# Start-up of the GpSimd queue in the attention block: initialisation of the constant key rows and of the padded value tiles

A Trainium2 kernel in raw Bass, reviewed for correctness before it was run.

## The reference

~~~python
import numpy as np
import jax
import jax.numpy as jnp
def _softmax(x, axis=-1):
    return jax.nn.softmax(x, axis=axis)
def _gelu(x):
    return jax.nn.gelu(x, approximate=True)
def _silu(x):
    return jax.nn.silu(x)
def _sigmoid(x):
    return jax.nn.sigmoid(x)
def _layernorm(x, axis=-1, eps=1e-05):
    m = jnp.mean(x, axis=axis, keepdims=True)
    v = jnp.var(x, axis=axis, keepdims=True)
    return (x - m) / jnp.sqrt(v + eps)
def _scatter_add(tgt, idx, src, axis=0):
    return tgt.at[idx].add(src)
def _segment_sum(src, seg, n):
    return jax.ops.segment_sum(src, seg, n)
kernel_name = 'mk_flamingo_gated_d1_seqx_r4_95a286'
def setup_inputs(seed: int=0):
    np.random.seed(seed)
    _w = jnp.asarray
    def _rec_inputs():
        import jax
        import jax.numpy as jnp
        _rk = jax.random.key(seed)
        x = 7.22e-05 + 1 * jax.random.normal(jax.random.fold_in(_rk, 1), (8, 512, 256), jnp.float32)
        _lenS = 512 - jax.random.randint(jax.random.fold_in(_rk, 7), (8,), 0, max(1, 512 // 4) + 1, jnp.int32)
        _lenS2 = 512 - jax.random.randint(jax.random.fold_in(_rk, 8), (8,), 0, max(1, 512 // 4) + 1, jnp.int32)
        _ctx_1024P = jax.random.normal(jax.random.fold_in(_rk, 11), (8, 16, 256), jnp.float32)
        _ctx_1024c = jax.random.dirichlet(jax.random.fold_in(_rk, 511), 0.3 * jnp.ones((16,), jnp.float32), (8, 512))
        _ctx_1024t = jnp.einsum('bsk,bkd->bsd', _ctx_1024c, _ctx_1024P)
        _ctx_1024t = _ctx_1024t * jax.lax.rsqrt(jnp.mean(jnp.square(_ctx_1024t)) + 1e-12) * 0.953939
        ctx_1024 = 4.13588e-05 + 0.999923 * (_ctx_1024t + 0.3 * jax.random.normal(jax.random.fold_in(_rk, 611), (8, 512, 256), jnp.float32))
        _g = jax.random.normal(jax.random.fold_in(_rk, 9001), (2, 1), jnp.float32)
        _g = jnp.sign(_g) * jnp.maximum(jnp.abs(_g), 1.0) + (_g == 0) * 1.0
        g_xattn = _g[0]
        g_ffn = _g[1]
        return (x, ctx_1024, g_xattn, g_ffn)
    x, ctx_1024, g_xattn, g_ffn = _rec_inputs()
    def _L0_xattn_setup():
        import jax, jax.numpy as jnp
        import numpy as np
        D_MODEL = 256
        NUM_HEADS = 16
        HEAD_DIM = D_MODEL // NUM_HEADS
        MAX_SEQ = 128
        def rope_tables(seq_len, dim):
            inv_freq = 1.0 / 10000.0 ** (jnp.arange(0, dim, 2, dtype=jnp.float32) / dim)
            t = jnp.arange(seq_len, dtype=jnp.float32)
            freqs = jnp.einsum('i,j->ij', t, inv_freq)
            emb = jnp.concatenate([freqs, freqs], axis=-1)
            return (jnp.cos(emb), jnp.sin(emb))
        def rotate_half(x):
            x1, x2 = jnp.split(x, 2, axis=-1)
            return jnp.concatenate([-x2, x1], axis=-1)
        key = jax.random.key(seed)
        ks = jax.random.split(key, 12)
        B, S, D = (16, 128, D_MODEL)
        s = 1.0 / np.sqrt(D)
        inp = {'query': jax.random.normal(ks[0], (B, S, D), jnp.float32), 'key': jax.random.normal(ks[1], (B, S, D), jnp.float32), 'value': jax.random.normal(ks[2], (B, S, D), jnp.float32), 'Wq': jax.random.normal(ks[3], (D, D), jnp.float32) * s, 'bq': jnp.zeros((D,), jnp.float32), 'Wk': jax.random.normal(ks[4], (D, D), jnp.float32) * s, 'bk': jnp.zeros((D,), jnp.float32), 'Wv': jax.random.normal(ks[5], (D, D), jnp.float32) * s, 'bv': jnp.zeros((D,), jnp.float32), 'Wo': jax.random.normal(ks[6], (D, D), jnp.float32) * s, 'bo': jnp.zeros((D,), jnp.float32)}
        return inp
    _L0_xattn_all = _L0_xattn_setup()
    _L0_xattn_in = {k: v for k, v in _L0_xattn_all.items() if k in ('Wq', 'bq', 'Wk', 'bk', 'Wv', 'bv', 'Wo', 'bo')}
    del _L0_xattn_all
    def _L0_ffn_setup():
        import jax, jax.numpy as jnp
        import numpy as np
        QMAX = 127.0
        def _ste_round(v):
            return v + jax.lax.stop_gradient(jnp.round(v) - v)
        def _act_fake_quant(x, clip_factor):
            scale = jax.nn.sigmoid(clip_factor) * jnp.max(jnp.abs(x)) / QMAX
            return jnp.clip(_ste_round(x / scale), -QMAX - 1.0, QMAX) * scale
        def _weight_fake_quant(w):
            scale = jnp.max(jnp.abs(w), axis=1, keepdims=True) / QMAX
            return jnp.clip(_ste_round(w / scale), -QMAX - 1.0, QMAX) * scale
        key = jax.random.key(seed)
        k1, k2, k3, k4 = jax.random.split(key, 4)
        B, S, H, I = (8, 2048, 256, 704)
        return {'x': jax.random.normal(k1, (B, S, H), dtype=jnp.float32), 'clip_x': jnp.full((1,), 4.0, dtype=jnp.float32), 'clip_down': jnp.full((1,), 4.0, dtype=jnp.float32), 'w_gate': jax.random.normal(k2, (I, H), dtype=jnp.float32) * 0.02, 'w_up': jax.random.normal(k3, (I, H), dtype=jnp.float32) * 0.02, 'w_down': jax.random.normal(k4, (H, I), dtype=jnp.float32) * 0.02}
    _L0_ffn_all = _L0_ffn_setup()
    _L0_ffn_in = {k: v for k, v in _L0_ffn_all.items() if k in ('clip_x', 'clip_down', 'w_gate', 'w_up', 'w_down')}
    del _L0_ffn_all
    return {'x': x, 'ctx_1024': ctx_1024, 'g_xattn': g_xattn, 'g_ffn': g_ffn, 'L0_xattn_Wq': _L0_xattn_in['Wq'], 'L0_xattn_bq': _L0_xattn_in['bq'], 'L0_xattn_Wk': _L0_xattn_in['Wk'], 'L0_xattn_bk': _L0_xattn_in['bk'], 'L0_xattn_Wv': _L0_xattn_in['Wv'], 'L0_xattn_bv': _L0_xattn_in['bv'], 'L0_xattn_Wo': _L0_xattn_in['Wo'], 'L0_xattn_bo': _L0_xattn_in['bo'], 'L0_ffn_clip_x': _L0_ffn_in['clip_x'], 'L0_ffn_clip_down': _L0_ffn_in['clip_down'], 'L0_ffn_w_gate': _L0_ffn_in['w_gate'], 'L0_ffn_w_up': _L0_ffn_in['w_up'], 'L0_ffn_w_down': _L0_ffn_in['w_down']}
def reference(x, ctx_1024, g_xattn, g_ffn, L0_xattn_Wq, L0_xattn_bq, L0_xattn_Wk, L0_xattn_bk, L0_xattn_Wv, L0_xattn_bv, L0_xattn_Wo, L0_xattn_bo, L0_ffn_clip_x, L0_ffn_clip_down, L0_ffn_w_gate, L0_ffn_w_up, L0_ffn_w_down):
    import jax
    import jax.numpy as jnp
    def _L0_xattn_ref(query, key, value, Wq, bq, Wk, bk, Wv, bv, Wo, bo):
        import jax, jax.numpy as jnp
        import numpy as np
        D_MODEL = 256
        NUM_HEADS = 16
        HEAD_DIM = D_MODEL // NUM_HEADS
        MAX_SEQ = 128
        def rope_tables(seq_len, dim):
            inv_freq = 1.0 / 10000.0 ** (jnp.arange(0, dim, 2, dtype=jnp.float32) / dim)
            t = jnp.arange(seq_len, dtype=jnp.float32)
            freqs = jnp.einsum('i,j->ij', t, inv_freq)
            emb = jnp.concatenate([freqs, freqs], axis=-1)
            return (jnp.cos(emb), jnp.sin(emb))
        def rotate_half(x):
            x1, x2 = jnp.split(x, 2, axis=-1)
            return jnp.concatenate([-x2, x1], axis=-1)
        B, S, D = query.shape
        H, Hd = (NUM_HEADS, HEAD_DIM)
        scale = Hd ** (-0.5)
        def proj(x, W, b):
            y = jnp.einsum('bsd,ed->bse', x, W) + b
            return y.reshape(B, S, H, Hd).transpose(0, 2, 1, 3)
        q = proj(query, Wq, bq)
        k = proj(key, Wk, bk)
        v = proj(value, Wv, bv)
        cos, sin = rope_tables(S, Hd)
        cos = cos[None, None]
        sin = sin[None, None]
        q = q * cos + rotate_half(q) * sin
        k = k * cos + rotate_half(k) * sin
        attn = jnp.einsum('bhqd,bhkd->bhqk', q, k) * scale
        attn_w = jax.nn.softmax(attn, axis=-1)
        out = jnp.einsum('bhqk,bhkd->bhqd', attn_w, v)
        out = out.transpose(0, 2, 1, 3).reshape(B, S, D)
        out = jnp.einsum('bsd,ed->bse', out, Wo) + bo
        return out
    def _L0_ffn_ref(x, clip_x, clip_down, w_gate, w_up, w_down):
        import jax, jax.numpy as jnp
        import numpy as np
        QMAX = 127.0
        def _ste_round(v):
            return v + jax.lax.stop_gradient(jnp.round(v) - v)
        def _act_fake_quant(x, clip_factor):
            scale = jax.nn.sigmoid(clip_factor) * jnp.max(jnp.abs(x)) / QMAX
            return jnp.clip(_ste_round(x / scale), -QMAX - 1.0, QMAX) * scale
        def _weight_fake_quant(w):
            scale = jnp.max(jnp.abs(w), axis=1, keepdims=True) / QMAX
            return jnp.clip(_ste_round(w / scale), -QMAX - 1.0, QMAX) * scale
        xq = _act_fake_quant(x, clip_x[0])
        gate = jnp.einsum('bsh,ih->bsi', xq, _weight_fake_quant(w_gate))
        up = jnp.einsum('bsh,ih->bsi', xq, _weight_fake_quant(w_up))
        h = _act_fake_quant(jax.nn.silu(gate) * up, clip_down[0])
        return jnp.einsum('bsi,hi->bsh', h, _weight_fake_quant(w_down))
    x = x + jnp.tanh(g_xattn[0]) * _L0_xattn_ref(_layernorm(x, axis=-1), ctx_1024, ctx_1024, L0_xattn_Wq, L0_xattn_bq, L0_xattn_Wk, L0_xattn_bk, L0_xattn_Wv, L0_xattn_bv, L0_xattn_Wo, L0_xattn_bo)
    x = x + jnp.tanh(g_ffn[0]) * _L0_ffn_ref(_layernorm(x, axis=-1), L0_ffn_clip_x, L0_ffn_clip_down, L0_ffn_w_gate, L0_ffn_w_up, L0_ffn_w_down)
    return x
_drawn_inputs = setup_inputs
def setup_inputs(seed=0):
    import zlib
    import numpy as np
    out = dict(_drawn_inputs(seed))
    spreads = {'L0_xattn_bq': (0.0, 0.673),
     'L0_xattn_bk': (0.0, 0.8),
     'L0_xattn_bv': (0.0, 0.1),
     'L0_xattn_bo': (0.0, 0.1)}
    factors = {}
    for name, (base, spread) in spreads.items():
        noise = np.random.default_rng([zlib.crc32(name.encode()), seed]).standard_normal(out[name].shape)
        drawn = base * np.exp(spread * noise) if base else spread * noise
        out[name] = jnp.asarray(drawn.astype(out[name].dtype))
    for name, factor in factors.items():
        out[name] = (out[name] * factor).astype(out[name].dtype)
    return out
~~~

## The kernel before

This version failed with a data race:

~~~text
RaceCondition: Serialization hazard (Pool instruction with Q7 core 0 writing SBUF partitions 96-111 then Pool instruction with Q7 core 6 writing SBUF partitions 96-111): the earlier instruction is Pool instruction #82 and engine Pool is only synchronized with Pool instructions through #78 when the current instruction issues; two Q7 cores both reading, or both writing, the same 16 SBUF partitions at the same time can corrupt data and hang the Pool engine (seen on trn2 hardware). Make the Pool engine wait for the earlier instruction's completion before it issues the current one.
Earlier instruction:
I-3770 :  PL Memset out=[dt.bfloat16@k6_3_set+196608:[[2048, 2], [1, 2048]]] mode=Const constant=16256  update:S[ones_ready]++1
Current instruction:
I-3771 :  PL Memset out=[dt.float32@v_u0_set+16:[[512, 128], [32, 16], [1, 16]]] mode=Const constant=0  update:S[v_blank]++1
~~~

Parts that the change does not touch are left out, as marked.

~~~python
from contextlib import ExitStack
import numpy as np
import concourse.bass as bass
from concourse import mybir
F32 = mybir.dt.float32
BF16 = mybir.dt.bfloat16
ALU = mybir.AluOpType
ACT = mybir.ActivationFunctionType
AX = mybir.AxisListType
B, S, D = 8, 512, 256
H, HD = 16, 16
INNER = 704
P = 128
NT = B * S // P
TPB = S // P
KC = D // P
HPU = 4
UPB = H // HPU
NU = B * UPB
TERMS_Q = (0, 0, 0, 1, 1, 2)
TERMS_K = (0, 1, 2, 0, 1, 0)
NTERM = len(TERMS_Q)
ROWS = NTERM * HD
MROWS = 2
EPS = 1e-5
QMAX = 127.0
MAGIC = 12582912.0
SCALE = HD ** -0.5
NI = INNER // P
REST = INNER - NI * P
NIC = NI + 1
PAIRS = NT // 8
SLOTS = 2 * NI + 1
DMA = 16
# ... lines 35 to 47 left out
def build(nc, a, scratch, out_dram):
    top = ExitStack()
    with top:
        def sb(stack, name, shape, dt=F32):
            return stack.enter_context(nc.sbuf_tensor(name, shape, dt))
        def ps(stack, name, shape, dt=F32):
            return stack.enter_context(nc.psum_tensor(name, shape, dt))
        def sem(name):
            return top.enter_context(nc.semaphore(name))
        X = sb(top, "X", [P, NT, D])
# ... lines 58 to 108 left out
        V = sb(mid, "V", [P, NT, D])
# ... lines 110 to 151 left out
        with nc.Block() as block:
# ... lines 153 to 183 left out
            @block.gpsimd
            def _(pool):
                nc.gpsimd.memset(b_raw[:], 0.0).then_inc(b_zero, 1)
                nc.gpsimd.memset(ident[:], 0.0).then_inc(ident_ready, 1)
                nc.gpsimd.memset(identb[:], 0.0).then_inc(ident_ready, 1)
                nc.gpsimd.memset(onesf[:], 1.0).then_inc(ident_ready, 1)
                nc.gpsimd.memset(onesb[:], 1.0).then_inc(ident_ready, 1)
                pool.wait_ge(ident_ready, 4)
                for m in (ident, identb):
                    nc.gpsimd.affine_select(out=m[:], in_=m[:], compare_op=ALU.not_equal, fill=1.0, base=0,
                                            pattern=[[-1, P]], channel_multiplier=1).then_inc(ident_ready, 1)
                ln1_gpsimd(pool)
            @block.vector
            def _(dve):
# ... lines 198 to 246 left out
        NSTORE = 3 * DMA
# ... lines 248 to 258 left out
        with nc.Block() as block:
# ... lines 260 to 396 left out
            @block.gpsimd
            def _(pool):
                def step(T, i, tail):
                    if behind(T, 1) and tail < 2:
                        q = (i - 1) % 2
                        pool.wait_ge(rot_ready, T)
                        if behind(T, 3):
                            pool.wait_ge(qkT_ready, T - 2)
                        nc.gpsimd.tensor_tensor(qk[q][:], rc[q][:], rs[q][:], ALU.add).then_inc(roped, 1)
                    if behind(T, 2):
                        j = (i - 2) % TPB
                        pool.wait_ge(mid_ready, T - 1)
                        nc.gpsimd.tensor_tensor(parts[j // 2][2][:, :, (j % 2) * P:(j % 2 + 1) * P], r1[i % 2][:],
                                                parts[j // 2][1][:, :, (j % 2) * P:(j % 2 + 1) * P], ALU.subtract).then_inc(lo_ready, 1)
                def body(b):
                    for i in range(TPB):
                        step(TPB * b + i, i, 0)
                over_batches(pool, body, B, False)
                step(NT, 0, 1)
                step(NT + 1, 1, 2)
# ... lines 417 to 437 left out
        NLOAD = 2 * NTERM * DMA
        ones_ready = sem("ones_ready")
        st_ready = sem("st_ready")
        exp_done = sem("exp_done")
# ... lines 442 to 458 left out
        ORDER = [[("MAX", 0), ("OUT", 0)],
# ... lines 460 to 462 left out
        FLAT = [f for g in ORDER for f in g]
        FIRST = [f for f in FLAT if f[0] == "MAX" or (f[0] == "OUT" and f[1] > 0)]
        TAIL = ["OUT", "AT0", "AT1", "WO0", "WO1"]
# ... lines 466 to 475 left out
        with nc.Block() as block:
# ... lines 477 to 503 left out
            def _(pe):
# ... lines 505 to 542 left out
                        pe.wait_ge(attn_ready, u - 1)
                    elif g == 0 or is_first(b):
                        max_taken(b, g)
                    elif g == 1:
                        pe.wait_ge(attnT_ready, 2 * b)
                    else:
                        pe.wait_ge(x1_ready, 2 * (b - 1) + g - 1)
                    pe.wait_ge(oT_ready, u)
                    for t in range(TPB):
                        last = nc.tensor.transpose(misc_ps[:, t * P:(t + 1) * P], oT[:, t * P:(t + 1) * P], ident[:])
                    last.then_inc(misc_ready, 1)
                def attn_transpose(b, hf):
                    if hf:
                        pe.wait_ge(attnT_ready, 2 * (b - 1) + 1)
                    elif not is_tail(b):
                        max_taken(b, 1)
                    pe.wait_ge(attn_ready, UPB * b)
                    for t in range(2):
                        for c in range(KC):
                            at = (2 * t + c) * P
                            last = nc.tensor.transpose(misc_ps[:, at:at + P], attn[:, 2 * hf + t, c * P:(c + 1) * P], ident[:])
                    last.then_inc(misc_ready, 1)
                def project(b, hf):
                    pe.wait_ge(attnT_ready, 2 * b)
                    if is_tail(b):
                        wait_if(pe, x1_ready, 2 * (b - 1) + hf)
                    elif is_last(b) and hf:
                        pe.wait_ge(attn_ready, UPB * b + 2)
                    else:
                        max_taken(b, 2 + hf)
                    for t in range(2):
                        for c in range(KC):
                            last = nc.tensor.matmul(misc_ps[:, t * D:(t + 1) * D], attnT[:, hf, t, c, :], woT[:, c, :],
                                                    start=(c == 0), stop=(c == KC - 1), skip_group_check=True)
                    last.then_inc(misc_ready, 1)
                def body(b):
                    for g in range(UPB):
                        u = UPB * b + g
                        mb, mg = (b, g + 2) if g < 2 else (b + 1, g - 2)
                        ahead = not (is_last(b) and g >= 2)
                        if ahead:
                            pe.wait_ge(unit_in[mg], NLOAD * (mb + 1))
                        pe.wait_ge(mrow_in[g], MROWS * DMA * (b + 1))
                        for kt in range(TPB):
                            for pair in range(2):
                                scores(b, g, kt, pair)
                                if ahead:
                                    for qt in (2 * pair, 2 * pair + 1):
                                        query_scores(mb, mg, kt, qt)
                                if pair == 0 and kt == 1 and not is_first(b):
                                    if g == 1:
                                        attn_transpose(b, 0)
                                    if g >= 2:
                                        project(b, g - 2)
                            if kt == 0:
                                if not (is_first(b) and g == 0):
                                    weigh(*((b, g - 1) if g else (b - 1, 3)), 3)
                                if not (is_last(b) and g == 3):
                                    max_transpose(b, g, u + 1)
                            else:
                                weigh(b, g, kt - 1)
                            if kt == 1 and g == 1 and not is_first(b):
                                attn_transpose(b, 1)
                            if kt == 2 and not (is_first(b) and g == 0):
                                out_transpose(b, g)
                pe.wait_ge(ones_ready, 1)
                for g in range(2):
                    pe.wait_ge(unit_in[g], NLOAD)
                    for h in range(HPU):
                        for qt in range(TPB):
                            query_scores(0, g, h, qt)
                    if g == 0:
                        max_transpose(None, 1, 0)
                over_batches(pe, body, B, True)
                weigh(B - 1, 3, 3)
                out_transpose(B, 0)
                for hf in range(2):
                    attn_transpose(B, hf)
                for hf in range(2):
                    project(B, hf)
            @block.scalar
            def _(act):
                def exps(b, g, kt):
                    s = TPB * (UPB * b + g) + kt
                    for pair in range(2):
                        act.wait_ge(st_ready, 2 * s + pair + 1)
                        if pair == 0 and not (is_first(b) and g == 0 and kt < 2):
                            act.wait_ge(pv_done, s - 1)
                        nc.scalar.activation(prob[kt % 2][:, 2 * pair:2 * pair + 2, :], st_ps[pair][:], ACT.Exp, scale=SCALE).then_inc(exp_done, 1)
                def max_high(kind_fill, g):
                    act.wait_ge(misc_ready, kind_fill + 1)
                    nc.scalar.activation(mhi[(g + 1) % 2][:], misc_ps[0:HPU * TPB, 0:P], ACT.Copy).then_inc(mhi_ready, 1)
                def take_out(b, g):
                    u = UPB * b + g
                    act.wait_ge(pv_done, TPB * u)
                    if not (is_first(b) and g <= 1):
                        act.wait_ge(misc_ready, fill_before_out(b, g) + 1)
                    nc.scalar.activation(oT[:], pv_ps[:], ACT.Copy).then_inc(oT_ready, 1)
                def fill_before_out(b, g):
                    if is_tail(b):
                        return fill("OUT", B - 1, 3)
                    if g:
                        return fill("OUT", b, g - 1)
                    return fill("OUT", b - 1, 3)
                def take_attn(b, hf):
                    act.wait_ge(misc_ready, fill(f"AT{hf}", b, 1) + 1)
                    nc.scalar.activation(attnT[:, hf].rearrange("p t c q -> p (t c q)"), misc_ps[:], ACT.Copy).then_inc(attnT_ready, 1)
                def body(b):
                    for g in range(UPB):
                        for kt in range(TPB):
                            exps(b, g, kt)
                            if kt == 0:
                                if not (is_first(b) and g == 0):
                                    take_out(b, g)
                                if not (is_last(b) and g == 3):
                                    max_high(fill("MAX", b, g), g)
                            if kt == 1 and g == 1 and not is_first(b):
                                take_attn(b, 0)
                                take_attn(b, 1)
                max_high(0, 1)
                over_batches(act, body, B, True)
                take_out(B, 0)
                for hf in range(2):
                    take_attn(B, hf)
            @block.vector
            def _(dve):
                def maxima(b, g, h, qts):
                    for qt in qts:
                        n = 16 * (UPB * b + g) + 4 * h + qt
                        dve.wait_ge(mx_ready, n + 1)
                        nc.vector.tensor_reduce(negm[g % 2][:, h * TPB + qt:h * TPB + qt + 1], mx_ps[qt % 2][:], op=ALU.max,
                                                axis=AX.X, negate=True).then_inc(mx_read, 1)
                def max_low(n, g):
                    dve.wait_ge(mhi_ready, n + 1)
                    nc.vector.tensor_tensor(mlo[(g + 1) % 2][:], misc_ps[0:HPU * TPB, 0:P], mhi[(g + 1) % 2][:], ALU.subtract)\
                        .then_inc(mlo_ready, 1)
                def normalise(b, g):
                    u = UPB * b + g
                    dve.wait_ge(misc_ready, fill("OUT", b, g) + 1)
                    src = misc_ps[:].rearrange("p (t h e) -> p t h e", t=TPB, h=HPU)
                    nc.vector.reciprocal(recip[:], src[:, :, :, HD]).then_inc(recip_ready, 1)
                    dve.wait_ge(recip_ready, u)
                    og = (g - 1) % UPB
                    dst = attn[:, :, og * HPU * HD:(og + 1) * HPU * HD].rearrange("p t (h d) -> p t h d", d=HD)
                    nc.vector.tensor_tensor(dst, src[:, :, :, 0:HD], recip[:].unsqueeze(3).broadcast_to([P, TPB, HPU, HD]), ALU.mult)\
                        .then_inc(attn_ready, 1)
                def residual(b, hf):
                    dve.wait_ge(misc_ready, fill(f"WO{hf}", b, 2 + hf) + 1)
                    dve.wait_ge(xb_ready, b)
                    xt = X[:, bass.ds(TPB * (b - 1) + 2 * hf, 2), :]
                    nc.vector.tensor_tensor(xt, misc_ps[:].rearrange("p (t d) -> p t d", t=2), xt, ALU.add).then_inc(x1_ready, 1)
                def x1_statistics(b, hf):
                    dve.wait_ge(x1_ready, 2 * (b - 1) + hf + 1)
                    for t in range(2):
                        T = TPB * (b - 1) + 2 * hf + t
                        nc.vector.bn_stats(stats[:, bass.ds(T, 1), :].rearrange("p o s -> p (o s)"),
                                           X[:, bass.ds(T, 1), :].rearrange("p o d -> p (o d)")).then_inc(x1_stats, 1)
                def body(b):
                    for g in range(UPB):
                        mb, mg = (b, g + 2) if g < 2 else (b + 1, g - 2)
                        ahead = not (is_last(b) and g >= 2)
                        for kt in range(TPB):
                            if ahead:
                                maxima(mb, mg, kt, (0, 1))
                            if kt == 1 and not (is_last(b) and g == 3):
                                max_low(UPB * b + g + 1, g)
                            if kt == 3 and not (is_first(b) and g == 0):
                                normalise(b, g)
                            if kt == 2 and g >= 2 and not is_first(b):
                                residual(b, g - 2)
                            if ahead:
                                maxima(mb, mg, kt, (2, 3))
                            if kt == 3 and g >= 2 and not is_first(b):
                                x1_statistics(b, g - 2)
                for i in range(NIC):
                    nc.vector.tensor_reduce(wmax[:, i:i + 1], wg[:, i, :], op=ALU.max, axis=AX.X, apply_absolute_value=True)
                    nc.vector.tensor_reduce(wmax[:, NIC + i:NIC + i + 1], wu[:, i, :], op=ALU.max, axis=AX.X, apply_absolute_value=True)
                for c in range(KC):
                    last = nc.vector.tensor_reduce(wmax[:, 2 * NIC + c:2 * NIC + c + 1], wd[:, c, 0:INNER], op=ALU.max, axis=AX.X,
                                                   apply_absolute_value=True)
                last.then_inc(w_step, 1)
                dve.wait_ge(w_step, 1)
                nc.vector.tensor_scalar(wscale[:], wmax[:], 1.0 / QMAX, None, ALU.mult).then_inc(w_step, 1)
                dve.wait_ge(w_step, 2)
                nc.vector.reciprocal(winv[:], wscale[:]).then_inc(w_scaled, 1)
                for g in range(2):
                    for h in range(HPU):
                        maxima(0, g, h, range(TPB))
                    if g == 0:
                        max_low(0, 1)
                over_batches(dve, body, B, True)
                normalise(B, 0)
                for hf in range(2):
                    residual(B, hf)
                    x1_statistics(B, hf)
            @block.gpsimd
            def _(pool):
                for g in range(UPB):
                    last = nc.gpsimd.memset(k6[g][ROWS:ROWS + MROWS, :, :], 1.0)
                last.then_inc(ones_ready, 1)
                for i in range(2):
                    nc.gpsimd.memset(v_u[i][:, :, :, HD:32], 0.0).then_inc(v_blank, 1)
                pool.wait_ge(v_blank, 2)
                for i in range(2):
                    nc.gpsimd.memset(v_u[i][:, :, :, HD:HD + 1], 1.0).then_inc(v_blank, 1)
                def unit_values(b, g):
                    u = UPB * b + g
                    if not (is_first(b) and g < 2):
                        pool.wait_ge(pv_done, TPB * (u - 1))
                    src = V[:, bass.ds(TPB * b, TPB), g * HPU * HD:(g + 1) * HPU * HD].rearrange("p t (h d) -> p t h d", d=HD)
                    nc.gpsimd.tensor_copy(v_u[g % 2][:, :, :, 0:HD], src).then_inc(v_unit, 1)
                def body(b):
                    for g in range(UPB):
                        if not (is_first(b) and g < 2):
                            unit_values(b, g)
                        if g == 2:
                            for t in range(TPB):
                                xt = X[:, bass.ds(TPB * b + t, 1), :].rearrange("p o d -> p (o d)")
                                last = nc.gpsimd.tensor_tensor(xt, xt, bo_b[:], ALU.add)
                            last.then_inc(xb_ready, 1)
                pool.wait_ge(v_blank, 4)
                for g in range(2):
                    unit_values(0, g)
                pool.wait_ge(w_scaled, 1)
                for w, col in ((wg, 0), (wu, NIC)):
                    for i in range(NIC):
                        nc.gpsimd.tensor_scalar(w[:, i, :], w[:, i, :], winv[:, col + i:col + i + 1], MAGIC, ALU.mult, ALU.add)
                for c in range(KC):
                    last = nc.gpsimd.tensor_scalar(wd[:, c, :], wd[:, c, :], winv[:, 2 * NIC + c:2 * NIC + c + 1], MAGIC, ALU.mult, ALU.add)
                last.then_inc(w_step, 1)
                pool.wait_ge(w_step, 3)
                for w, wi in ((wg, wgq), (wu, wuq), (wd, wdq)):
                    nc.gpsimd.tensor_scalar(wi[:], w[:], -MAGIC, 1.0, ALU.add, ALU.mult)
                over_batches(pool, body, B, False)
        psB.close()
        stB.close()
        mid.close()
        wgT = sb(top, "wgT", [P, KC, NIC * P], BF16)
        wuT = sb(top, "wuT", [P, KC, NIC * P], BF16)
        wdT = sb(top, "wdT", [P, NIC, D], BF16)
        hmax = sb(top, "hmax", [P, PAIRS * SLOTS])
        xmax = sb(top, "xmax", [P, 4])
        amax = sb(top, "amax", [P, 2])
        gmax = sb(top, "gmax", [P, 2])
        ascale = sb(top, "ascale", [P, 2])
        ainv = sb(top, "ainv", [P, 2])
        gscale = sb(top, "gscale", [P, 2 * NIC])
        diag = sb(top, "diag", [P, KC, P])
        dscale = sb(top, "dscale", [P, D])
        magic = sb(top, "magic", [P, 2])
        hst = sb(top, "hst", [P, PAIRS * SLOTS, 512])
        stX = ExitStack()
        xn2 = sb(stX, "xn2", [P, NT, D])
        psC = ExitStack()
        wT_ps = [ps(psC, f"wT_ps{i}", [P, 8, P], BF16) for i in range(5)]
        ds_ps = ps(psC, "ds_ps", [P, D])
        wT_ready = sem("wT_ready")
        c_step = sem("c_step")
        xmax_ready = sem("xmax_ready")
        diag_ready = sem("diag_ready")
        ds_ready = sem("ds_ready")
        gmax_ready = sem("gmax_ready")
        with nc.Block() as block:
            @block.vector
            def _(dve):
                ln2_vector(dve)
                for c in range(KC):
                    nc.vector.tensor_scalar(diag[:, c, :], ident[:], wscale[:, 2 * NIC + c:2 * NIC + c + 1], None, ALU.mult).then_inc(diag_ready, 1)
                nc.vector.memset(magic[:, 0:1], MAGIC)
                nc.vector.memset(magic[:, 1:2], -MAGIC)
                dve.wait_ge(ln2_ready, 1)
                for t in range(NT):
                    nc.vector.tensor_scalar(xn2[:, t, :], X[:, t, :], mean[:, t:t + 1], rstd[:, t:t + 1], ALU.subtract, ALU.mult)\
                        .then_inc(c_step, 1)
                for i in range(4):
                    dve.wait_ge(c_step, 8 * i + 8)
                    nc.vector.tensor_reduce(xmax[:, i:i + 1], xn2[:, 8 * i:8 * i + 8, :].rearrange("p t d -> p (t d)"), op=ALU.max,
                                            axis=AX.X, apply_absolute_value=True).then_inc(c_step, 1)
                dve.wait_ge(c_step, NT + 4)
                nc.vector.tensor_reduce(amax[:, 0:1], xmax[:], op=ALU.max, axis=AX.X).then_inc(xmax_ready, 1)
                dve.wait_ge(gmax_ready, 1)
                nc.vector.tensor_scalar(ascale[:, 0:1], gmax[:, 0:1], clips[:, 0:1], None, ALU.mult).then_inc(c_step, 1)
                dve.wait_ge(c_step, NT + 5)
                nc.vector.reciprocal(ainv[:, 0:1], ascale[:, 0:1])
                nc.vector.tensor_scalar(gscale[:], wscale[:, 0:2 * NIC], ascale[:, 0:1], None, ALU.mult)
                dve.wait_ge(ds_ready, 1)
                nc.vector.tensor_scalar(dscale[:], ds_ps[:], tanhg[:, 1:2], None, ALU.mult)
            @block.gpsimd
            def _(pool):
                ln2_gpsimd(pool)
                pool.wait_ge(xmax_ready, 1)
                nc.gpsimd.partition_all_reduce(gmax[:, 0:1], amax[:, 0:1], P, bass.bass_isa.ReduceOp.max).then_inc(gmax_ready, 1)
            @block.tensor
            def _(pe):
                jobs = [(w[:, i, c * P:(c + 1) * P]) for w in (wgq, wuq) for c in range(KC) for i in range(NIC)]
                jobs += [wdq[:, c, i * P:(i + 1) * P] for i in range(NIC) for c in range(KC)]
                for n, src in enumerate(jobs):
                    last = nc.tensor.transpose(wT_ps[n // 8][:, n % 8, :], src, identb[:])
                    if n % 8 == 7 or n == len(jobs) - 1:
                        last.then_inc(wT_ready, 1)
                pe.wait_ge(diag_ready, KC)
                for c in range(KC):
                    last = nc.tensor.matmul(ds_ps[:, c * P:(c + 1) * P], onesf[:], diag[:, c, :], start=True, stop=True, skip_group_check=True)
                last.then_inc(ds_ready, 1)
            @block.scalar
            def _(act):
                pieces = [(wgT[:].rearrange("p c (i q) -> p (c i) q", q=P), 0, 12), (wuT[:].rearrange("p c (i q) -> p (c i) q", q=P), 12, 24),
                          (wdT[:].rearrange("p i (c q) -> p (i c) q", q=P), 24, 36)]
                for bank in range(5):
                    act.wait_ge(wT_ready, bank + 1)
                    for dst, lo, hi in pieces:
                        s, e = max(lo, 8 * bank), min(hi, 8 * bank + 8)
                        if s < e:
                            nc.scalar.activation(dst[:, s - lo:e - lo, :], wT_ps[bank][:, s - 8 * bank:e - 8 * bank, :], ACT.Copy)
        psC.close()
        stD = ExitStack()
        xr = [w[:, 0:4, :] for w in (wg, wu)]
        wd_flat = wd[:].rearrange("p c n -> p (c n)")
        sil = [wd_flat[:, 512 * i:512 * (i + 1)] for i in range(3)]
        xq = [sb(stD, f"xq{i}", [P, 4, D], BF16) for i in range(2)]
        xqT = [sb(stD, f"xqT{i}", [P, KC, 512], BF16) for i in range(2)]
        psD = ExitStack()
        g_ps = [ps(psD, f"g_ps{i}", [P, 512]) for i in range(3)]
        u_ps = [ps(psD, f"u_ps{i}", [P, 512]) for i in range(3)]
        xqT_ps = ps(psD, "xqT_ps", [P, KC, 512], BF16)
        xr_ready = sem("xr_ready")
        xc_ready = sem("xc_ready")
        xq_ready = sem("xq_ready")
        xqT_ready = sem("xqT_ready")
        xqT_kept = sem("xqT_kept")
        gu_ready = sem("gu_ready")
        sil_ready = sem("sil_ready")
        h_ready = sem("h_ready")
        hmax_ready = sem("hmax_ready")
        SLOT = [(0, c) for c in range(NI)] + [(1, c) for c in range(NI)] + [(None, NI)]
        def ring_done(s, n):
            return n - 1 if s < SLOTS % 3 else n - 2
        def over_pairs(eng, body):
            body(0)
            with eng.Fori(1, PAIRS) as p:
                body(p)
        with nc.Block() as block:
            @block.tensor
            def _(pe):
                def body(p):
                    first = isinstance(p, int)
                    for s, (ck, c) in enumerate(SLOT):
                        n = SLOTS * p + s
                        if s in (0, NI):
                            k = s // NI
                            pe.wait_ge(xq_ready, 2 * p + k + 1)
                            if not (first and k == 0):
                                pe.wait_ge(xqT_kept, 2 * p + k)
                            for kc in range(KC):
                                for t in range(4):
                                    last = nc.tensor.transpose(xqT_ps[:, kc, t * P:(t + 1) * P], xq[k][:, t, kc * P:(kc + 1) * P], identb[:])
                            last.then_inc(xqT_ready, 1)
                            pe.wait_ge(xqT_kept, 2 * p + k + 1)
                        if not (first and s < 3):
                            pe.wait_ge(h_ready, ring_done(s, n))
                        r = s % 3
                        for dst, w in ((g_ps[r], wgT), (u_ps[r], wuT)):
                            if ck is None:
                                for k in range(2):
                                    lo = NI * P + k * REST
                                    for kc in range(KC):
                                        last = nc.tensor.matmul(dst[k * REST:(k + 1) * REST, :], w[:, kc, lo:lo + REST], xqT[k][:, kc, :],
                                                                start=(kc == 0), stop=(kc == KC - 1))
                            else:
                                for kc in range(KC):
                                    last = nc.tensor.matmul(dst[:], w[:, kc, c * P:(c + 1) * P], xqT[ck][:, kc, :],
                                                            start=(kc == 0), stop=(kc == KC - 1))
                        last.then_inc(gu_ready, 1)
                over_pairs(pe, body)
            @block.scalar
            def _(act):
                def quantise(p, k):
                    if not (isinstance(p, int) and p == 0):
                        act.wait_ge(xq_ready, 2 * (p - 1) + k + 1)
                    nc.scalar.activation(xr[k], xn2[:, bass.ds(8 * p + 4 * k, 4), :], ACT.Identity, bias=magic[:, 0:1],
                                         scale=ainv[:, 0:1]).then_inc(xr_ready, 1)
                def body(p):
                    first = isinstance(p, int)
                    for k in range(2):
                        quantise(p, k)
                    for s, (ck, c) in enumerate(SLOT):
                        n = SLOTS * p + s
                        act.wait_ge(gu_ready, n + 1)
                        if not (first and s < 3):
                            act.wait_ge(h_ready, ring_done(s, n))
                        nc.scalar.activation(sil[s % 3], g_ps[s % 3][:], ACT.Silu, scale=gscale[:, c:c + 1]).then_inc(sil_ready, 1)
                over_pairs(act, body)
            @block.vector
            def _(dve):
                def body(p):
                    first = isinstance(p, int)
                    for s, (ck, c) in enumerate(SLOT):
                        n = SLOTS * p + s
                        if s in (0, NI):
                            k = s // NI
                            dve.wait_ge(xr_ready, 2 * p + k + 1)
# ... lines 944 to 961 left out
            @block.gpsimd
            def _(pool):
                pool.wait_ge(hmax_ready, PAIRS * SLOTS + 1)
                nc.gpsimd.partition_all_reduce(gmax[:, 1:2], amax[:, 1:2], P, bass.bass_isa.ReduceOp.max)
        psD.close()
# ... lines 967 to 985 left out
        EORDER = [0, 1, 2, 3, 4, 10, 5, 6, 7, 8, 9]
        with nc.Block() as block:
# ... lines 988 to 1047 left out
            @block.gpsimd
            def _(pool):
                def body(p):
                    for m in range(4):
                        n = 4 * p + m
                        pool.wait_ge(y1_ready, n + 1)
                        if not (isinstance(p, int) and m < 2):
                            pool.wait_ge(out_done[m % 2], DMA * (2 * p + m // 2))
                        nc.gpsimd.tensor_tensor(y2[m % 2][:], y1[m % 2][:], X[:, bass.ds(8 * p + 2 * m, 2), :], ALU.add).then_inc(y2_ready, 1)
                over_pairs(pool, body)
            @block.sync
            def _(sp):
# ... lines 1060 to 1075 left out
def kernel(x, ctx_1024, g_xattn, g_ffn, L0_xattn_Wq, L0_xattn_bq, L0_xattn_Wk, L0_xattn_bk, L0_xattn_Wv, L0_xattn_bv,
# ... lines 1077 to 1089 left out
    for name, value in flat.items():
        value = np.ascontiguousarray(value)
        arrays[f"in_{name}"] = value
        aps[name] = nc.dram_tensor(f"in_{name}", value.shape, mybir.dt.from_np(value.dtype), kind="ExternalInput").ap()
    scratch = nc.dram_tensor("qk_parts", (3, 4, P, B * S), BF16, kind="Internal").ap()
    out = nc.dram_tensor("out", (B * S, D), F32, kind="ExternalOutput").ap()
# ... lines 1096 to 1099 left out
~~~

## The change

The attention block appends two rows of ones to each key tile, so the scores matmul can subtract the row maximum through its contraction. It also pads each head's value slice to 32 columns, with a column of ones for the softmax denominator and zeros after it. GpSimd writes both sets of constants before the first unit. The change makes GpSimd wait for its ones-row memsets to complete before it starts on the value tiles, because the two sets give the same SBUF partitions to different Q7 cores.

~~~diff
--- before.py
+++ after.py
@@ -739,8 +739,9 @@
             def _(pool):
                 for g in range(UPB):
                     last = nc.gpsimd.memset(k6[g][ROWS:ROWS + MROWS, :, :], 1.0)
                 last.then_inc(ones_ready, 1)
+                pool.wait_ge(ones_ready, 1)
                 for i in range(2):
                     nc.gpsimd.memset(v_u[i][:, :, :, HD:32], 0.0).then_inc(v_blank, 1)
                 pool.wait_ge(v_blank, 2)
                 for i in range(2):
~~~

## The check

The check is the build for the chip, then a run in the instruction-level simulator with its race detector on. The run must end, and the outputs must be finite and agree with the reference within bounds. The ways it can end:

A. it passes
B. a data race: two accesses to the same memory (SBUF, PSUM or DRAM) that nothing orders, a PSUM bank conflict among them
C. a semaphore race: a wait that different increments can meet, or an increment or clear that is not ordered with a wait and can change what the wait sees
D. deadlock or hang: instructions wait on each other for ever, whether the build finds the cycle, the simulator stops, or the run times out
E. NaN or inf turns up in an output or on the way
F. wrong values: finite, but they differ from the reference by more than the check allows
G. a read of memory that was never written or still holds another tile's data, or an access out of bounds
H. the build refuses the kernel: no space, an operand or instruction that the hardware rules do not allow, or a check of the builder such as low-precision accumulation
I. the chip stops the program with an error

## The review, before the run

**The reported pair.** `k6[g][ROWS:ROWS + MROWS]` starts at partition 96 (`ROWS = 6 * 16`). The tool message shows that core 0 serves these two rows. The memset of `v_u[i]` covers 128 partitions, so core 6 serves partitions 96-111. The Trainium skill's "GPSIMD Engine Reference" says consecutive Pool instructions are not a barrier between cores, and that a wait on the producer's completion is needed.

The new `pool.wait_ge(ones_ready, 1)` is such a wait. Only the fourth k6 memset increments, through `last.then_inc(ones_ready, 1)`. That is #82, the instruction named in the message. All four memsets run on core 0 in order, so waiting for #82 covers #79 to #81.

**Other Pool pairs of this kind.** Ahead of the k6 memsets, the message says Pool was synchronised through #78, so the preceding block is closed off. After the wait, the visible Pool work in this block appears to start at partition 0 with all 128 rows: the `v_u` memsets, `tensor_copy` from `V`, the add into `X`, and the `tensor_scalar` passes over `wg`, `wu`, `wd`. The core-to-partition map is then constant. The later `partition_all_reduce` into `gmax[:, 0:1]` follows `ln2_gpsimd`, apparently through `ln2_ready`, DVE and `xmax_ready`. The second one is alone in its block.

**Self-wait and semaphore.** The increment precedes the wait on the same queue, so it cannot block for ever. `ones_ready` has one increment and two readers, Pool and `pe.wait_ge(ones_ready, 1)`. No other increment can meet either wait.

**`v_blank`.** Two zero fills reach 2 before the ones columns, and two more increments reach 4 before `unit_values`. The overlapping column `HD` is therefore ordered.

**`w_step`.** DVE raises it to 1 and 2. Pool passes `w_scaled` before adding the third increment, and then waits for 3. This is safe.

**`v_u` reuse.** `pool.wait_ge(pv_done, TPB * (u - 1))` means unit u-2 is fully consumed. That is correct for two buffers.

**`prob` reuse.** ACT waits for `pv_done >= s - 1`, so step s-2 has finished. This is safe.

**`misc_ps`, one bank shared by PE, ACT and DVE.**
- For MAX, ACT reads first, and DVE reads after `mhi_ready`.
- For OUT in steady state, the PE waits are `max_taken`, `attnT_ready >= 2b`, and `x1_ready >= 2(b-1)+g-1`. They match the counts after AT1, WO0 and WO1.
- In the last batch with g=3 there is no MAX fill, and `project` waits for `attn_ready >= 4b+2`, which is `normalise(b, 2)`.

**Tail counts with B=8.** `normalise` runs 3+28 times before the tail, so `attn_ready` is 31 when `out_transpose(8, 0)` asks for u-1=31. `take_out` waits for `pv_done` 128. The second `attn_transpose` waits for `attnT_ready` 15, reached by the first tail copy. `project` waits for 16, then for `x1_ready` 14 and 15. All are reachable.

**`attn` and `attnT` reuse.** `normalise(b, 1)` waits for the OUT fill, which PE issues after AT0 and AT1. `take_attn` waits for a fill later than the previous batch's `project`. Both are ordered.

**`residual`.** `xb_ready >= b` covers the bias add for batch b-1, and `x1_statistics` waits for its own half. This is safe.

**Later blocks.** `c_step` reaches 32+4+1=37, which is `NT + 5`. The transpose jobs number 36 and fit five banks of eight. The gate and up banks plus `xqT_ps` use seven banks.

**Numerics.** The change leaves every value alone. The six-term bf16 split and the high/low maximum look accurate enough. Rounding ties in the fake quantisation remain a small risk.

**Least trusted.** The previous run stopped at the very start of this block. The omitted bodies of `scores`, `weigh`, `max_transpose` and `fill`, the row-maximum DMAs and the final blocks are not shown to have run in this form. Any second fault would lie there rather than at the new wait.

Chances: A 0.75, B 0.08, C 0.03, D 0.03, E 0.01, F 0.06, G 0.02, H 0.01, I 0.01.

Forecast: A

## The result

The version passed the check.

## Why

**What the earlier run settles.** The version before the change stopped on one pair of Pool writes. These were the last key-row memset, into `k6_3_set`, and the first value fill, into `v_u0_set`. The change adds only `pool.wait_ge(ones_ready, 1)` between the two, and the new version passes. That decides the cause and the cure.

**Why the pair collided.** The two memsets touch different bytes. The key write starts at element 196608 with a row step of 2048, which is partition 96, and it covers two rows. The tool gives it to core 0. The value fill covers 128 partitions, so partitions 96-111 fall to core 6. The message objects to two cores writing the same 16 partitions at once, whatever the bytes.

**Why the wait covers it.** `last.then_inc(ones_ready, 1)` sits on the fourth memset, the one the message calls #82. Pool was synchronised only through #78, which fits four key memsets numbered #79 to #82. All four start at partition 96 with two rows. The message reports no hazard among them.

**Slips that would have broken it (not run).**
- With the increment on the first key memset, a wait for 1 would leave #82 open and the same report should return.
- With the new wait below the first `v_u` fill, the reported pair would be unchanged.
- With `ones_ready` awaited at 2, Pool would stop for ever, since the printed code increments it once. PE's `pe.wait_ge(ones_ready, 1)` would still pass, and PE would presumably stall later for want of `v_u` data, in `weigh`, whose body is omitted.

**The rest of Pool's start.** The zero fill and the ones column overlap at column `HD`. `pool.wait_ge(v_blank, 2)` stands between them, and `pool.wait_ge(v_blank, 4)` precedes the first `unit_values`. The visible Pool work that follows starts at partition 0 with 128 rows, so each core keeps its partitions.

**Buffers that are used again.** `v_u` has two buffers, and unit u waits for `pv_done` at `TPB * (u - 1)`, so unit u-2 is consumed. `misc_ps` passes among PE, ACT and DVE through counted semaphores. At the tail, `attn_ready` has 3 + 28 = 31 increments when `out_transpose(B, 0)` asks for `u - 1` = 31. A wait one higher there would hang: the 32nd increment comes from `normalise(B, 0)`, which needs that transpose (not run).

**A counter with two kinds of increment.** `c_step` is raised by the 32 normalisations and then by the four reductions that wait on it at 8, 16, 24 and 32. All are Vector instructions on one queue, so the count stands for the intended prefix. After the reductions it is 36, and the scale makes it 37, which is `NT + 5`.

**What is not settled.** The pass shows that the whole kernel met the check in the simulator. It does not show that each other wait is needed, because none was left out in a run shown. Nor does it show why the tool named #82 and not an earlier key memset.

## On a chip

The tool message says that this kind of overlap was seen on trn2 hardware to corrupt data and hang the Pool engine, and no chip run is shown for the repaired order. The Trainium skill's "ScalarE: Activation LUTs" gives `exp` a generation budget of 400 ULP; nothing shown says whether the simulator models those tables, so the error margin on a chip is open.

## The review in hindsight

The forecast was right. The step that decided it was finding the increment on the instruction that the message names: "Only the fourth k6 memset increments, through `last.then_inc(ones_ready, 1)`. That is #82". The review then looked for a second pair of the same kind. It found that the visible Pool work after the wait keeps one map from cores to partitions.

It also closed two ways in which an added wait can do harm. The increment comes first on the same queue, so the wait cannot block for ever. `ones_ready` has one increment and two readers, so no other increment can meet it.

One check was thinner than it reads. For `c_step` the review confirmed only the final count of 37. It did not take up the waits at `8 * i + 8`, whose counter is also raised by the reductions that follow them. Queue order on the Vector engine makes these safe, but that needed saying.

Its caution about the omitted bodies was fair, because the earlier run had stopped before they were shown to work in this form. The pass has now covered them.

## What to carry to other kernels

When a GpSimd instruction on a few partitions that do not start at 0 stands next to one on all 128, work out which core serves which partitions in each. Two writes to different bytes can still be a hazard if two cores share a 16-partition group. The cure here was a wait on the completion semaphore of the earlier instruction. Where one increment stands on the last instruction of a group, check that its completion also covers the others, as it did here, where all four memsets cover the same two partitions. For any wait added on the engine that also increments, check that the increment stands earlier in the queue and that the awaited count can be reached.
